# A change to a kernel

A Trainium2 kernel in Tile. Each change is traced through the code before it is run; then its result is given, and at the end why.

## The inputs

From the reference program:

~~~python
kernel_name = 'mk_cond_resid_d1_seqx_r2_0a40cd'
_drawn_inputs = setup_inputs
def setup_inputs(seed: int=0):
    np.random.seed(seed)
    _w = jnp.asarray
    def _rec_inputs():
        import jax
        import jax.numpy as jnp
        _rk = jax.random.key(seed)
        x = -0.000125 + 0.9999 * jax.random.normal(jax.random.fold_in(_rk, 1), (8, 512, 512), jnp.float32)
        _lenS = 512 - jax.random.randint(jax.random.fold_in(_rk, 7), (8,), 0, max(1, 512 // 4) + 1, jnp.int32)
        _lenS2 = 512 - jax.random.randint(jax.random.fold_in(_rk, 8), (8,), 0, max(1, 512 // 4) + 1, jnp.int32)
        cond_1024 = -0.00493535 + 1.00056 * jax.random.normal(jax.random.fold_in(_rk, 11), (8, 512), jnp.float32)
        return (x, cond_1024)
    x, cond_1024 = _rec_inputs()
    def _L0_cond_setup():
        import jax, jax.numpy as jnp
        import numpy as np
        INPUT_DIM = 512
        LATENT_DIM = 512
        key = jax.random.key(seed)
        ks = jax.random.split(key, 8)
        B, T = (64, 256)
        concat_dim = INPUT_DIM + LATENT_DIM
        s = lambda fan_in: 1.0 / np.sqrt(fan_in)
        return {'x': jax.random.normal(ks[0], (B, T, INPUT_DIM), dtype=jnp.float32), 'h0': jax.random.normal(ks[1], (B, LATENT_DIM), dtype=jnp.float32), 'w_W': jax.random.uniform(ks[2], (concat_dim, 2 * LATENT_DIM), jnp.float32, -s(concat_dim), s(concat_dim)), 'w_b': jax.random.uniform(ks[3], (2 * LATENT_DIM,), jnp.float32, -s(concat_dim), s(concat_dim)), 'wx_W': jax.random.uniform(ks[4], (INPUT_DIM, LATENT_DIM), jnp.float32, -s(INPUT_DIM), s(INPUT_DIM)), 'wx_b': jax.random.uniform(ks[5], (LATENT_DIM,), jnp.float32, -s(INPUT_DIM), s(INPUT_DIM)), 'wh_W': jax.random.uniform(ks[6], (LATENT_DIM, LATENT_DIM), jnp.float32, -s(LATENT_DIM), s(LATENT_DIM)), 'wh_b': jax.random.uniform(ks[7], (LATENT_DIM,), jnp.float32, -s(LATENT_DIM), s(LATENT_DIM))}
    _L0_cond_all = _L0_cond_setup()
    _L0_cond_in = {k: v for k, v in _L0_cond_all.items() if k in ('w_W', 'w_b', 'wx_W', 'wx_b', 'wh_W', 'wh_b')}
    del _L0_cond_all
    return {'x': x, 'cond_1024': cond_1024, 'L0_cond_w_W': _L0_cond_in['w_W'], 'L0_cond_w_b': _L0_cond_in['w_b'], 'L0_cond_wx_W': _L0_cond_in['wx_W'], 'L0_cond_wx_b': _L0_cond_in['wx_b'], 'L0_cond_wh_W': _L0_cond_in['wh_W'], 'L0_cond_wh_b': _L0_cond_in['wh_b']}
def setup_inputs(seed=0):
    import zlib
    import numpy as np
    out = dict(_drawn_inputs(seed))
    spreads = {}
    factors = {'L0_cond_w_b': 25.789, 'L0_cond_wx_b': 2.765, 'L0_cond_wh_b': 5.617}
    for name, (base, spread) in spreads.items():
        noise = np.random.default_rng([zlib.crc32(name.encode()), seed]).standard_normal(out[name].shape)
        drawn = base * np.exp(spread * noise) if base else spread * noise
        out[name] = jnp.asarray(drawn.astype(out[name].dtype))
    for name, factor in factors.items():
        out[name] = (out[name] * factor).astype(out[name].dtype)
    return out
~~~

## The kernel

This version passes the check below.

~~~python
from contextlib import ExitStack
import concourse.bass as bass
import concourse.tile as tile
from concourse import mybir
from concourse._compat import with_exitstack
F32 = mybir.dt.float32
BF16 = mybir.dt.bfloat16
AF = mybir.ActivationFunctionType
ALU = mybir.AluOpType
PSUM = bass.MemoryType.PSUM
P = 128
NQ = 4
GS = 4
B = 8
HU = 64
DVE_FILL = 23
IDLE = 4
LAST = 4
SYNC = mybir.DependencyInfo(mybir.DependencyClass.Sync, mybir.DependencyReason.DATA)
ORDER = "A0 A1 A2 A3 D0 D1 D2 D3 H2 H3"
FIRST = "A0 x A1 x A2 x A3 D0 D1 D2 D3 H0 H1 H2 H3"
BANKS = {"A": 256, "D": 128, "H": 64}
HALF = 192
WIDE = 384
SUMS = ((2,), (2,), (2, 1), (2, 1), (1,), (1, 3), (3,), (3, 3))
Q01, Q23 = slice(0, 64), slice(64, 128)
COLS = slice(64, 448)
SC = slice(128, 512)
XP = {"A": slice(0, 256), "X": slice(256, 384), "D": slice(384, 512), "H": slice(512, 576)}
@with_exitstack
def tile_cond_rnn_residual(
    ctx: ExitStack,
    tc: tile.TileContext,
    x: bass.AP,
    xh: bass.AP,
    wx_d: bass.AP,
    wa_d: bass.AP,
    wd_d: bass.AP,
    wd3_d: bass.AP,
    bias_d: bass.AP,
    out: bass.AP,
    TC: int,
):
    nc = tc.nc
    NCH = x.shape[0]
    T = NCH * TC
    NG = T // GS
    const = ctx.enter_context(tc.tile_pool(name="const", bufs=1))
    xin_p = ctx.enter_context(tc.tile_pool(name="xin", bufs=4))
    out_p = ctx.enter_context(tc.tile_pool(name="outp", bufs=3))
    work = ctx.enter_context(tc.tile_pool(name="work", bufs=4))
    psum = ctx.enter_context(tc.tile_pool(name="psum", bufs=1, space=PSUM))
    xins = {}
    NX = NQ * TC * B // 2
    head = const.tile([P, NX + NQ * B], F32, name="head")
    nc.scalar.dma_start(out=head, in_=xh)
    hin = head[:, NX:].rearrange("p (k b) -> p k b", k=NQ)
    def load_x(c, half=slice(0, 2)):
        if c < NCH:
            if c not in xins:
                xins[c] = xin_p.tile([P, 2, NQ, TC * B // 2], F32, tag="xin", name=f"xin_{c}")
            nc.sync.dma_start(
                out=xins[c][:, half], in_=x[c].rearrange("p (e k n) -> p e k n", e=2, k=NQ)[:, half]
            )
    def x_of(c, k, t, n):
        e, t = divmod(t, TC // 2)
        if c == 0 and e == 0:
            first = head[:, :NX].rearrange("p (k n) -> p k n", k=NQ)
            return first[:, k, t * B : (t + n) * B]
        return xins[c][:, e, k, t * B : (t + n) * B]
    rows4 = const.tile([P, 512], F32, name="rows4")
    nc.vector.memset(rows4, 0.0)
    nc.scalar.dma_start(out=rows4[0:128:32], in_=bias_d)
    wx = const.tile([P, NQ, NQ, 384], F32, name="wx")
    for k in range(NQ):
        nc.sync.dma_start(out=wx[:, k], in_=wx_d[k])
    wa = const.tile([P, NQ, NQ, 256], F32, name="wa")
    for k in range(NQ):
        nc.sync.dma_start(out=wa[:, k], in_=wa_d[k])
    wd = const.tile([P, NQ, NQ, 128], F32, name="wd")
    nc.sync.dma_start(out=wd[:, :3], in_=wd_d)
    nc.sync.dma_start(out=wd[:, 3], in_=wd3_d)
    load_x(0, 1)
    def pair(n, name, rows, slots):
        return const.tile([P, 2, rows, slots], F32, name=name).rearrange("p c n s -> p n c s")
    NH = 2 * GS
    hT = [[pair(n, f"hT{n}{i}", 32, 3) for i in range(NH)] for n in "AB"]
    md0 = [[pair(n, f"md0{n}{i}", 32, m) for i in range(2)] for n, m in (("A", 2), ("B", 3))]
    md1 = [[pair(n, f"md1{n}{i}", 32, m) for i in range(2)] for n, m in (("A", 2), ("B", 3))]
    hd0 = [[pair(n, f"hd0{n}{i}", B, 3) for i in range(2)] for n in "AB"]
    zeros = const.tile([P, 512], F32, name="zeros")
    nc.vector.memset(zeros, 0.0)
    none = const.tile([P, 128], BF16, name="none")
    nc.vector.memset(none, 0.0)
    ones = const.tile([P, NQ, 32], F32, name="ones")
    nc.vector.memset(ones, 0.0)
    for j in range(NQ):
        nc.vector.memset(ones[32 * j : 32 * j + 1, j], 1.0)
    nc.scalar.activation(const.tile([P, 1], F32, name="table"), zeros[:, :1], AF.Sigmoid)
    for n, t_ in enumerate(hd0[0] + hd0[1] + md0[0] + md0[1] + hT[0] + hT[1] + md1[1]):
        (nc.vector if n < DVE_FILL else nc.gpsimd).memset(t_, 0.0)
    for t_ in md0[1]:
        nc.gpsimd.memset(t_[:, :, :, 1], 1.0)
    for t_ in hd0[0] + hd0[1]:
        nc.gpsimd.memset(t_[:, :, :, 1], -1.0)
    idle = const.tile([P, IDLE], F32, name="idle")
    tw = [const.tile([P, 2, 2, WIDE], F32, name=f"tw{n}") for n in range(4)]
    sx = [[const.tile([P, 2, GS * B], F32, name=f"sx{n}{q}") for q in range(2)] for n in range(4)]
    step_bias = const.tile([P, HALF], F32, name="stepbias")
    xs = [const.tile([P, 576], F32, name=f"xs{n}") for n in range(2)]
    u2 = const.tile([P, WIDE], F32, name="u2")
    u3 = const.tile([P, WIDE], F32, name="u3")
    both = const.tile([P, WIDE], F32, name="both")
    def state(hf, i, slot=2):
        s = i % GS
        return hT[hf][i % NH][:, B * s : B * s + B, :, slot]
    ctx.enter_context(tc.manual_schedule())
    banks = [
        {n: psum.tile([P, w], F32, name=f"{n}{q}") for n, w in BANKS.items()}
        for q in range(2)
    ]
    xps = [psum.tile([P, 512], F32, name=f"xp{q}") for q in range(2)]
    def mm(out_, lhsT, rhs, start=False):
        nc.tensor.matmul(
            out_, lhsT, rhs, start=start, stop=False, skip_group_check=True
        )
    for t_ in list(banks[0].values()) + list(banks[1].values()):
        mm(t_, none, none[:, :1].broadcast_to([P, t_.shape[1]]), start=True)
    def warm():
        mm(xps[1], zeros[:, :128], zeros)
    mm(xps[1], zeros[:, :128], zeros, start=True)
    warm()
    mm(xps[0], ones.rearrange("p j m -> p (j m)"), rows4, start=True)
    bias = const.tile([P, 512], F32, name="bias")
    nc.vector.tensor_copy(bias, xps[0])
    for t_ in xs:
        nc.gpsimd.memset(t_[:, :64], 0.0)
        nc.gpsimd.tensor_copy(t_[:, 64:128], bias[:, :64])
        nc.gpsimd.tensor_copy(t_[:, 512:], bias[:, 448:])
    for hf in range(2):
        for slot in (0, 2):
            nc.vector.tensor_copy(
                state(hf, 0, slot), hin[:, 2 * hf : 2 * hf + 2].rearrange("p c b -> p b c")
            )
    written = {}
    def act(key, out_, in_, func, **kw):
        inst = nc.scalar.activation(out_, in_, func, **kw).ins
        if key in written:
            tc.declare_no_dep(inst, written[key], reason="ordered through VectorE")
        written[key] = inst
        return inst
    def seed(g):
        nc.scalar.copy(xps[g % 2][:, COLS], bias[:, COLS])
    def prefill(g):
        c, t0 = divmod(g * GS, TC)
        for k in range(NQ):
            for j in range(NQ):
                mm(
                    xps[g % 2][32 * j : 32 * j + 32, 64:448],
                    x_of(c, k, t0, GS),
                    wx[:, k, j, :],
                )
            yield
    def prefill_two():
        yield from prefill(2)
        yield from prefill(3)
    def source(g, c0, c1):
        return xs[g % 2][:, c0:c1] if g else xps[0][:, c0 - 64 : c1 - 64]
    def spread(g, names):
        for n in names:
            skip = 64 if n == "A" and not g else 0
            nc.scalar.copy(banks[g % 2][n][:, skip:], source(g, XP[n].start + skip, XP[n].stop))
    def turn_x(g, e):
        c0 = XP["X"].start + 32 * e
        nc.vector.transpose(md1[e // 2][g % 2][:, :, e % 2, 1 + e // 2], source(g, c0, c0 + 32))
    def wx_of(kh, nh):
        return wx[:, 2 * kh : 2 * kh + 2, 2 * nh : 2 * nh + 2]
    def x_half(o, n, kh):
        return x_of(o // 2, slice(2 * kh, 2 * kh + 2), 8 * (o % 2) + GS * n, GS)
    def weight_sum(n, k=slice(0, 2), j=slice(0, 2)):
        a, b = [
            (wx_of(0, 1), wx_of(0, 0)),
            (wx_of(1, 1), tw[0]),
            (wx_of(1, 1), wx_of(0, 1)),
            (wx_of(1, 0), tw[1]),
        ][n]
        at = (slice(0, P), k, j)
        nc.vector.tensor_tensor(tw[n][at], a[at], b[at], ALU.subtract)
    def x_sum(o, n):
        t_ = [q[o % 2] for q in sx]
        a, b, op = [
            (x_half(o, 1, 0), x_half(o, 1, 1), ALU.add),
            (t_[0], x_half(o, 0, 0), ALU.subtract),
            (x_half(o, 0, 0), x_half(o, 1, 0), ALU.subtract),
            (x_half(o, 0, 1), t_[1], ALU.subtract),
        ][n]
        nc.gpsimd.tensor_tensor(t_[n], a, b, op)
    def products(o):
        t_ = [q[o % 2] for q in sx]
        p1 = (0, x_half(o, 0, 0), wx_of(0, 0))
        p2 = (0, x_half(o, 0, 1), wx_of(1, 0))
        p3 = (0, t_[3], wx_of(1, 1))
        p4 = (1, x_half(o, 1, 1), tw[3])
        p6 = (0, t_[1], tw[1])
        p7 = (1, t_[2], tw[2])
        def pair(left, right, k, c0=0, c1=WIDE):
            for j in range(NQ):
                bank, lhs, rhs = left if j < 2 else right
                mm(
                    xps[bank][32 * j : 32 * j + 32, COLS.start + c0 : COLS.start + c1],
                    lhs[:, k],
                    rhs[:, k, j % 2, c0:c1],
                    start=right is p7 and k == 0 and j >= 2,
                )
        def shared(k):
            for j in range(NQ):
                c0 = HALF * (1 - j // 2)
                mm(
                    xps[j // 2][32 * j : 32 * j + 32, COLS.start : COLS.start + HALF],
                    t_[0][:, k],
                    tw[0][:, k, j % 2, c0 : c0 + HALF],
                )
        pair(p1, p7, 0)
        yield
        pair(p1, p7, 1)
        yield
        pair(p2, p6, 0)
        yield
        pair(p2, p6, 1)
        yield
        pair(p4, p3, 0, 0, 288)
        yield
        pair(p4, p3, 0, 288)
        shared(0)
        yield
        shared(1)
        pair(p4, p3, 1, 0, 96)
        yield
        pair(p4, p3, 1, 96)
        yield
    def take(it, n=None):
        while n is None or n > 0:
            if next(it, it) is it:
                return
            n = None if n is None else n - 1
    def x_side():
        for o in range(2, NG // 2):
            yield from products(o)
    seed(1)
    take(prefill(0))
    warm()
    later = x_side()
    first = {1: prefill(1), 2: prefill_two()}
    weight_sum(0)
    spread(0, "HDA")
    for e in range(NQ):
        turn_x(0, e)
    pool_done = {}
    summed = []
    for i in range(T):
        g, s = divmod(i, GS)
        c, t = divmod(i, TC)
        ps = banks[g % 2]
        if t == 0 and c > 0:
            load_x(c + 3)
        if t == 0:
            ot = out_p.tile([P, TC, NQ, B], F32, tag="ot", name=f"ot_{c}")
        for n in (ORDER if i else FIRST).split():
            if n == "x":
                take(first[1], 1)
                continue
            bank, k = n[0], int(n[1])
            hs = hT[k // 2][i % NH][:, :, k % 2, 2]
            to, w_ = {
                "A": (ps["A"], wa) if k < 2 else (ps["A"][:, 64:], wa[:, :, :, 64:]),
                "D": (ps["D"], wd),
                "H": (ps["H"], wa[:, :, :, :64]),
            }[bank]
            if bank == "A" and i == 0:
                to, w_ = xps[0][:, :HALF], wa[:, :, :, 64:]
            for j in range(NQ):
                mm(to[32 * j : 32 * j + 32, :], hs, w_[:, k, j])
        if 1 <= i < 4:
            take(first[2], 2 if i == 3 else 3)
        else:
            take(later if i else first[1], 1)
        rows = slice(B * s, B * s + B)
        def scan(c_, out_, d0, d1):
            return nc.vector.tensor_tensor_scan(
                *[t_[:, :, c_].rearrange("p n c s -> p (n c s)") for t_ in (out_, d0, d1)],
                0.0,
                ALU.mult,
                ALU.add,
            ).ins
        pa = ps["A"][:, HU:] if i else xps[0][:, :HALF]
        raw = {
            "h": (pa[:, :HU], ps["H"]),
            "z": (pa[:, HU : 2 * HU], ps["D"][:, :HU]),
            "r": (pa[:, 2 * HU :], ps["D"][:, HU:]),
        }
        def turned(n, hf):
            t_ = work.tile([P, 2, 32], F32, tag=f"t{n}{hf}", name=f"t{n}{hf}_{i}")
            inst = nc.vector.transpose(t_.rearrange("p c n -> p (c n)"), raw[n][hf]).ins
            return t_[:, :, rows], inst
        r_done = [None, None]
        h_done = [None, None]
        def turn_r(hf):
            tr, _ = turned("r", hf)
            r_done[hf] = act(
                ("r", hf, g % 2, s),
                md0[hf][g % 2][:, rows, :, 1 + hf].rearrange("p n c -> p c n"),
                tr,
                AF.Sigmoid,
            )
        def turn_h(hf):
            inst = nc.vector.transpose(
                md1[hf][g % 2][:, :, :, hf].rearrange("p n c -> p c n"), raw["h"][hf]
            ).ins
            h_done[hf] = inst
            if hf == 0 and i + 1 - NH in pool_done:
                tc.add_manual_dep(inst, pool_done[i + 1 - NH].name, SYNC)
        def turn_z(hf):
            tz, _ = turned("z", hf)
            inst = nc.vector.memset(idle[:, IDLE - 2 + hf : IDLE - 1 + hf], 0.0).ins
            tc.add_manual_dep(inst, h_done[hf].name, SYNC)
            act(
                ("zc", hf, i % 2),
                hd0[hf][i % 2][:, :, :, 2].rearrange("p n c -> p c n"),
                tz,
                AF.Sigmoid,
                scale=-1.0,
            )
        def turn_part():
            nc.vector.transpose(md1[1][g % 2][:, :, :, 0].rearrange("p n c -> p c n"), ps["A"][:, :HU])
        ms = [
            work.tile([P, 2, B, 2 + hf], F32, tag=f"m{hf}", name=f"m{hf}_{i}").rearrange("p c n s -> p n c s")
            for hf in range(2)
        ]
        def memory(hf, q):
            c_ = slice(q, q + 1)
            scan(c_, ms[hf], md0[hf][g % 2][:, rows], md1[hf][g % 2][:, rows])
            act(("n", hf, q, i % NH), state(hf, i, 1)[:, :, c_], ms[hf][:, :, c_, 1 + hf], AF.Tanh)
        def update(hf, q):
            s1 = (i + 1) % GS
            new = hT[hf][(i + 1) % NH][:, B * s1 : B * s1 + B]
            return scan(slice(q, q + 1), new, hd0[hf][i % 2], hT[hf][i % NH][:, rows])
        turn_r(0)
        turn_h(0)
        turn_z(0)
        memory(0, 0)
        memory(0, 1)
        if i:
            turn_part()
        turn_r(1)
        update(0, 0)
        turn_h(1)
        turn_z(1)
        if i == 0:
            seed(2)
        memory(1, 0)
        update(0, 1)
        if i == T - 1:
            nc.gpsimd.tensor_tensor(
                ot[:, t, :2, :].rearrange("p c n -> p n c"),
                x_of(c, slice(0, 2), t, 1).rearrange("p c n -> p n c"),
                state(0, T),
                ALU.add,
            )
        memory(1, 1)
        update(1, 0)
        update(1, 1)
        for hf in range(2):
            act(("h", hf, (i + 1) % NH), state(hf, i + 1, 0), state(hf, i + 1), AF.Copy)
        if i < 3:
            load_x(i + 1)
        o, u = divmod(i, 2 * GS)
        nxt, two = o + 1 < NG // 2, o + 2 < NG // 2
        if i == 0:
            nc.scalar.copy(xs[1][:, SC], xps[1][:, COLS])
            spread(1, "H")
            turn_x(1, 0)
        add_ = nc.vector.tensor_tensor
        if u == 3 and o and nxt:
            add_(xs[0][Q23, SC], xps[0][Q23, COLS], both[Q23], ALU.add)
        elif u == 7 and two:
            nc.vector.tensor_copy(xs[0][Q01, SC], xps[0][Q01, COLS])
        elif u == 0 and o and nxt:
            add_(u3[Q23], xps[1][Q23, COLS], u2[Q23], ALU.add)
        ahead = 2 * o + (1 if u < 3 else 2 if u < 7 else 3)
        if ahead < NG:
            turn_x(ahead, (u + 1) % GS)
        lo = slice(COLS.start, COLS.start + HALF)
        if u == 0:
            spread(2 * o + 1, "D")
            if o and nxt:
                nc.scalar.copy(xps[0][Q01, lo], step_bias[Q01])
                nc.scalar.copy(xps[1][Q23, lo], step_bias[Q23])
        elif u == 1:
            spread(2 * o + 1, "A")
            if o == 0:
                seed(3)
        elif u == 2:
            if o == 0:
                nc.scalar.copy(xs[0][:, SC], xps[0][:, COLS])
            elif nxt:
                nc.scalar.copy(both[Q23, HALF:], xps[0][Q01, lo])
                nc.vector.tensor_copy(both[Q23, :HALF], xps[1][Q23, lo])
            if two:
                nc.scalar.copy(xps[0][Q01, COLS], bias[Q01, COLS])
        elif u == 3:
            if o == 0:
                nc.scalar.copy(xs[1][:, SC], xps[1][:, COLS])
            if two:
                x_sum(o + 2, 2)
        elif u == 4 and nxt:
            if o:
                add_(xs[1][Q01, SC], xps[1][Q01, COLS], u3[Q23], ALU.add)
            spread(2 * o + 2, "A")
            if two:
                x_sum(o + 2, 0)
        elif u == 5 and nxt:
            if o:
                add_(xs[1][Q23, SC], u3[Q23], both[Q23], ALU.add)
            if two:
                nc.scalar.copy(xps[0][Q23, COLS], xps[0][Q01, COLS])
                x_sum(o + 2, 1)
            spread(2 * o + 2, "D")
        elif u == 6 and nxt:
            spread(2 * o + 2, "H")
            if two:
                nc.vector.memset(xps[1][Q01, COLS], 0.0)
                x_sum(o + 2, 3)
        elif u == 7 and nxt:
            if two:
                nc.scalar.copy(u2[Q23], xps[0][Q23, COLS])
            spread(2 * o + 3, "H")
        if i < len(SUMS):
            for n in SUMS[i]:
                weight_sum(n, *divmod(summed.count(n), 2))
                summed.append(n)
        if i == 4:
            for to, c_ in ((Q01, slice(256, 448)), (Q23, slice(64, 256))):
                nc.vector.tensor_tensor(step_bias[to], bias[Q23, c_], bias[Q01, c_], ALU.subtract)
        for n in range(IDLE - 2):
            nc.vector.memset(idle[:, n : n + 1], 0.0)
        def add(hf, engine):
            return engine.tensor_tensor(
                ot[:, t, 2 * hf : 2 * hf + 2, :].rearrange("p c n -> p n c"),
                x_of(c, slice(2 * hf, 2 * hf + 2), t, 1).rearrange("p c n -> p n c"),
                state(hf, i + 1),
                ALU.add,
            ).ins
        def store(t0):
            n = NQ * B
            nc.sync.dma_start(
                out=out[c][:, n * t0 : n * (t + 1)],
                in_=ot[:, t0 : t + 1].rearrange("p t k b -> p (t k b)"),
            )
        if i == T - 1:
            add(1, nc.vector)
            store(TC - LAST)
            continue
        for hf in (1, 0):
            pool_done[i + 1] = add(hf, nc.gpsimd)
        if c == NCH - 1:
            if t == TC - LAST - 1:
                store(0)
        elif t == TC - 1:
            store(0)
            xins.pop(c)
_OUTS = [((8, 512, 512), "float32")]
def kernel(**inputs):
    import numpy as _np
    import concourse.bacc as _bacc
    import concourse.tile as _tile
    from concourse import mybir as _mybir
    from concourse.bass_utils import run_bass_kernel_spmd as _run
    f = {k: _np.ascontiguousarray(v) for k, v in inputs.items()}
    x = f["x"]
    Bn, T, D = x.shape
    TC = 16
    NCH = T // TC
    c_ = _np.ascontiguousarray
    def units(a):
        a = a.reshape((4, 4, 32) + a.shape[1:])
        a = _np.moveaxis(a, 1, 2)
        return a.reshape((128, 4) + a.shape[3:])
    w, wxm, whm = f["L0_cond_w_W"], f["L0_cond_wx_W"], f["L0_cond_wh_W"]
    wb_, wxb, whb = f["L0_cond_w_b"], f["L0_cond_wx_b"], f["L0_cond_wh_b"]
    def quads(a):
        return a.reshape(-1, 4, 128)
    def cat(*parts):
        return _np.concatenate([quads(a)[:, :, u] for a, u in parts], 2)
    half_a, half_b, both = slice(0, 64), slice(64, 128), slice(0, 128)
    r, z = w[:, :512], w[:, 512:]
    def chunks(a):
        return c_(units(a).swapaxes(0, 1))
    wx_d = chunks(cat((z[:D], half_a), (r[:D], half_a), (wxm, both), (z[:D], half_b), (r[:D], half_b)))
    wa_d = chunks(cat((whm, half_b), (whm, half_a), (z[D:], half_a), (r[D:], half_a)))
    wd = units(cat((z[D:], half_b), (r[D:], half_b)))
    wd_d, wd3_d = c_(wd[:, :3]), c_(wd[:, 3])
    rb, zb = wb_[:512], wb_[512:]
    bias_d = c_(
        cat((whb, half_a), (zb, half_a), (rb, half_a), (wxb, both), (zb, half_b), (rb, half_b), (whb, half_b))[0]
    )
    xd = units(_np.moveaxis(x, 2, 0))
    xd = xd.reshape(128, 4, Bn, NCH, 2, TC // 2).transpose(3, 0, 4, 1, 5, 2)
    xd = c_(xd).reshape(NCH, 128, 4 * TC * Bn)
    h0 = units(f["cond_1024"].T).reshape(128, 4 * Bn)
    xh_d = c_(_np.concatenate([xd[0, :, : 2 * TC * Bn], h0], 1))
    nc = _bacc.Bacc("TRN2", target_bir_lowering=False, num_devices=1)
    arrays, args = {}, []
    for name, a in (
        ("x", xd), ("xh", xh_d), ("wx", wx_d), ("wa", wa_d), ("wd", wd_d), ("wd3", wd3_d), ("bias", bias_d),
    ):
        arrays[f"in_{name}_dram"] = a
        args.append(
            nc.dram_tensor(f"in_{name}_dram", a.shape, _mybir.dt.from_np(a.dtype), kind="ExternalInput").ap()
        )
    args.append(nc.dram_tensor("out_0_dram", xd.shape, _mybir.dt.float32, kind="ExternalOutput").ap())
    with _tile.TileContext(nc) as tc:
        tile_cond_rnn_residual(tc, *args, TC)
    o = _run(nc, [arrays], core_ids=[0]).results[0]["out_0_dram"]
    o = o.reshape(NCH, 4, 32, TC, 4, Bn).transpose(5, 0, 3, 1, 4, 2)
    return c_(o).reshape(Bn, T, D)
~~~

## The check

Each version is built for the chip and then run in the instruction-level simulator with its race detector on. The run must end, and the outputs must be finite and agree with the reference within bounds. A version can fail by a data race, a semaphore race, a deadlock, NaN or inf, wrong values, a read of memory that it has not written, or a refusal by the build. The simulator fills memory that was never written with NaN and refuses most reads of bytes that still belong to an earlier tile. Tile gives a tile its slot at its first write; tiles of one tag take their slots in the order in which the code first writes them, while other ready work may be reordered; a deadlock over slots is found when the kernel is built.

## Change 1, to the kernel above

~~~diff
--- before.py
+++ after.py
@@ -210,7 +210,7 @@
                     xps[bank][32 * j : 32 * j + 32, COLS.start + c0 : COLS.start + c1],
                     lhs[:, k],
                     rhs[:, k, j % 2, c0:c1],
-                    start=right is p7 and k == 0 and j >= 2,
+                    start=right is p7 and k == 0 and c0 == 0 and j >= 2,
                 )
         def shared(k):
             for j in range(NQ):
@@ -220,24 +220,28 @@
                     t_[0][:, k],
                     tw[0][:, k, j % 2, c0 : c0 + HALF],
                 )
-        pair(p1, p7, 0)
-        yield
-        pair(p1, p7, 1)
+        pair(p1, p7, 0, 0, 128)
+        if o > 2:
+            yield
+        pair(p1, p7, 0, 128)
+        pair(p1, p7, 1, 0, 64)
+        yield
+        pair(p1, p7, 1, 64)
         yield
         pair(p2, p6, 0)
         yield
         pair(p2, p6, 1)
         yield
-        pair(p4, p3, 0, 0, 288)
-        yield
-        pair(p4, p3, 0, 288)
+        pair(p4, p3, 0, 0, 320)
+        yield
+        pair(p4, p3, 0, 320)
         shared(0)
+        pair(p4, p3, 1, 0, 64)
         yield
         shared(1)
-        pair(p4, p3, 1, 0, 96)
-        yield
-        pair(p4, p3, 1, 96)
-        yield
+        pair(p4, p3, 1, 64, 192)
+        yield
+        pair(p4, p3, 1, 192)
     def take(it, n=None):
         while n is None or n > 0:
             if next(it, it) is it:
@@ -293,20 +297,15 @@
                 ALU.add,
             ).ins
         pa = ps["A"][:, HU:] if i else xps[0][:, :HALF]
-        raw = {
-            "h": (pa[:, :HU], ps["H"]),
-            "z": (pa[:, HU : 2 * HU], ps["D"][:, :HU]),
-            "r": (pa[:, 2 * HU :], ps["D"][:, HU:]),
-        }
+        raw = {"h": (pa[:, :HU], ps["H"]), "z": (pa[:, HU : 2 * HU],), "r": (pa[:, 2 * HU :],)}
         def turned(n, hf):
             t_ = work.tile([P, 2, 32], F32, tag=f"t{n}{hf}", name=f"t{n}{hf}_{i}")
             inst = nc.vector.transpose(t_.rearrange("p c n -> p (c n)"), raw[n][hf]).ins
             return t_[:, :, rows], inst
-        r_done = [None, None]
         h_done = [None, None]
         def turn_r(hf):
             tr, _ = turned("r", hf)
-            r_done[hf] = act(
+            act(
                 ("r", hf, g % 2, s),
                 md0[hf][g % 2][:, rows, :, 1 + hf].rearrange("p n c -> p c n"),
                 tr,
@@ -319,10 +318,7 @@
             h_done[hf] = inst
             if hf == 0 and i + 1 - NH in pool_done:
                 tc.add_manual_dep(inst, pool_done[i + 1 - NH].name, SYNC)
-        def turn_z(hf):
-            tz, _ = turned("z", hf)
-            inst = nc.vector.memset(idle[:, IDLE - 2 + hf : IDLE - 1 + hf], 0.0).ins
-            tc.add_manual_dep(inst, h_done[hf].name, SYNC)
+        def sigma_z(hf, tz):
             act(
                 ("zc", hf, i % 2),
                 hd0[hf][i % 2][:, :, :, 2].rearrange("p n c -> p c n"),
@@ -330,6 +326,23 @@
                 AF.Sigmoid,
                 scale=-1.0,
             )
+        def settle(hf):
+            inst = nc.vector.memset(idle[:, IDLE - 2 + hf : IDLE - 1 + hf], 0.0).ins
+            tc.add_manual_dep(inst, h_done[hf].name, SYNC)
+        def turn_z(hf):
+            tz, _ = turned("z", hf)
+            settle(hf)
+            sigma_z(hf, tz)
+        def turn_rz():
+            t_ = work.tile([P, 4, 32], F32, tag="trz", name=f"trz_{i}")
+            nc.vector.transpose(t_.rearrange("p c n -> p (c n)"), ps["D"])
+            act(
+                ("r", 1, g % 2, s),
+                md0[1][g % 2][:, rows, :, 2].rearrange("p n c -> p c n"),
+                t_[:, 2:, rows],
+                AF.Sigmoid,
+            )
+            sigma_z(1, t_[:, :2, rows])
         def turn_part():
             nc.vector.transpose(md1[1][g % 2][:, :, :, 0].rearrange("p n c -> p c n"), ps["A"][:, :HU])
         ms = [
@@ -351,14 +364,14 @@
         memory(0, 1)
         if i:
             turn_part()
-        turn_r(1)
+        turn_rz()
         update(0, 0)
         turn_h(1)
-        turn_z(1)
+        update(0, 1)
+        settle(1)
         if i == 0:
             seed(2)
         memory(1, 0)
-        update(0, 1)
         if i == T - 1:
             nc.gpsimd.tensor_tensor(
                 ot[:, t, :2, :].rearrange("p c n -> p n c"),
~~~

### Trace

1. Hunks in order.
 - `pair`: `start` gains `c0 == 0`. This touches the flags on `xps[1]`, partitions 64 to 127.
 - `products`: pieces are recut at 128, 64, 320 and 192 columns. A yield is added under `if o > 2`, and the yield after the last piece is gone.
 - `raw`: the second halves of "z" and "r" are dropped, and so is `r_done`.
 - `turn_z` is split into `settle` and `sigma_z`.
 - `turn_rz` is new. It uses tag "trz", shape [128, 4, 32], from `ps["D"]`.
 - Loop body: `turn_rz()` replaces `turn_r(1)`, `update(0, 1)` moves ahead of `settle(1)` and `memory(1, 0)`, and `turn_z(1)` goes.

2. Start flags. Does the recut leave one start per bank and quadrant? For k=0, columns 0 to 128, j=2 and j=3 each set start on `xps[1]`. The Trainium skill's PSUM page says this clears the written bits of the whole 2 KiB bank on the quadrants written, and not the data. The following `pair(p1, p7, 0, 128)` has c0=128, so it has no start. It finds clear bits and overwrites. `pair(p1, p7, 1, 0, 64)` has c0=0 but k=1, so it also has no start and accumulates on columns already written by k=0. j=2 and j=3 lie in separate quadrants, so neither clears the other. The flags are sound.

3. Column coverage.
 - p1/p7, k=0: 0..128 and 128..384. k=1: 0..64 and 64..384.
 - p4/p3, k=0: 0..320 and 320..384. k=1: 0..64, 64..192 and 192..384.
 - `shared(0)` and `shared(1)` each occur once.

 Every product is covered exactly once.

4. Pacing for o=2. `take(later, 1)` runs at i=4 and after, near the top of each step.
 - i=4: p1/p7 k=0 whole, and k=1 columns 0..64 (no yield between, since o is 2).
 - i=5: k=1 columns 64 on.
 - i=6: p2/p6 k=0.
 - i=7: p2/p6 k=1.
 - i=8: p4/p3 k=0 columns 0..320.
 - i=9: the rest of k=0, `shared(0)`, and k=1 columns 0..64.
 - i=10: `shared(1)` and columns 64..192, then yield.
 - i=11: `pair(p4, p3, 1, 192)`. `products(2)` then returns without a yield.

 `yield from products(o)` in `x_side` therefore moves on to o=3 inside the same `next` call. It issues `pair(p1, p7, 0, 0, 128)` and stops at `if o > 2: yield`. The period stays 8, but the first slice of products(o+1) now lands at u=3 instead of u=4.

5. Does that earlier slice destroy accumulators still in use? At i=11 it writes `xps[0]` partitions 0 to 63 and `xps[1]` partitions 64 to 127, columns 64..192. The seed `nc.scalar.copy(xps[0][Q01, COLS], bias[Q01, COLS])` is at u=2, i=10. It precedes the slice, after `both` had read `xps[0][Q01, lo]`. The old `xps[1][Q23]` was last read at u=2 by `nc.vector.tensor_copy(both[Q23, :HALF], xps[1][Q23, lo])`. The read of `xps[0][Q23]` at u=3 concerns other quadrants. PSUM contents survive the move.

6. Are the operands of the earlier slice ready? p1 takes `x_half(3, 0, 0)`, which is chunk 1, loaded by `load_x(i + 1)` at i=0. p7 is `(1, t_[2], tw[2])` with `t_ = [q[o % 2] for q in sx]`, so for o=3 it reads `sx[2][1]`. `tw[2]` is complete after i=3 from `SUMS`.

 Who writes `sx[2][1]`? Only `x_sum(o', 2)` with odd o' does. The sole call for n=2 is in the branch `elif u == 3:` under `if two: x_sum(o + 2, 2)`. Body o=0 at i=3 calls x_sum(2, 2), which writes `sx[2][0]`. Body o=1 at i=11 calls x_sum(3, 2), the first write of `sx[2][1]`.

7. Order inside step 11. `take(later if i else first[1], 1)` stands directly after the A, D and H matmuls. The branch `elif u == 3` stands much later, after the updates and copies. So the matmuls with `lhs[:, k]` equal to `sx[2][1][:, 0]` are traced before `nc.gpsimd.tensor_tensor(t_[n], a, b, op)`. No initial memset covers `sx`: the memset list holds `hd0`, `md0`, `hT` and `md1` only. Tile adds no dependency that makes a read wait for a write that comes after it in the code. With `manual_schedule` the code's order stands on each engine in any case.

 In the passing version the first read was at i=12, one step after the write, so the pacing there kept this ordered. The new boundary breaks it. This is a read of never-written SBUF at i=11.

8. Could `if o > 2` avoid it? No: only o=2 escapes, as its slice is at i=4, after the write at i=3, with or without that yield. For o=3 the slice is exactly the one pulled back. For o=4 at i=19 it would read `sx[2][0]` holding the o=2 difference, giving stale values in columns 0..128, k=0. That is a second effect of the same cause, met later.

9. Other sums.
 - p6 reads `sx[1]` at u=6, and x_sum(…, 1) is at u=5.
 - `sx[3]` is written at u=6 and read at u=0.
 - `sx[0]` is written at u=4 and read by `shared` at u=1.

 These hold for o=3 too: u=4 finishes k=0, u=5 runs k=1 from column 64, and u=6 begins p2/p6.

10. `turn_rz`. The source is `ps["D"]`, 128 columns: z in 0..64 and r in 64..128, as `wd` is concatenated. The transposed tile [128, 128] gives blocks 0 and 1 for z and 2 and 3 for r. `t_[:, 2:, rows]` goes to `md0[1]` slot 2, matching the old `1 + hf`. `t_[:, :2, rows]` goes to `hd0[1]`. One PSUM input and an fp32 SBUF output suit VectorE. Tag "trz" takes 4 × 512 bytes and replaces "tr1" and "tz1" at 4 × 256 each, so space is unchanged.

11. `update(0, 1)` moved up. It reads `hd0[0]`, written by `turn_z(0)`'s Sigmoid, and column 1 of `hT[0]`, whose slot 1 comes from `memory(0, 1)`'s Tanh. Both are traced earlier. `settle(1)` uses `h_done[1]`, set by `turn_h(1)` two lines before, so the name is bound.

12. Weighing. The gate rewrite and the start flags hold. The recut matmul stream reads `sx[2][1]` at i=11 ahead of its first write, on every schedule. That is met before any stale value at i=19 and before any output comparison. The forecast is a read of unwritten memory. NaN in the outputs would be the consequence if that read were let through.

Verdict before the run: it reads memory that it has not written, or goes out of bounds (chance of passing: 4 in 100).

### Result

The version read memory that it had not written, or went out of bounds.

~~~text
RuntimeError: Attempt to read data for sbuf tensor sx21_172 (id: 54) accessed memory that's uninitialized
~~~

## Trying a fix

Steps 6 and 7 found this fault: `sx21` in the message is `sx[2][1]`, read at i=11 by the first slice of products(3) ahead of `x_sum(3, 2)`. The repair issues that sum at u=2, one step earlier, and keeps the recut matmul stream.

~~~diff
--- before.py
+++ after.py
@@ -421,9 +421,8 @@
             if two:
                 nc.scalar.copy(xps[0][Q01, COLS], bias[Q01, COLS])
+                x_sum(o + 2, 2)
         elif u == 3:
             if o == 0:
                 nc.scalar.copy(xs[1][:, SC], xps[1][:, COLS])
-            if two:
-                x_sum(o + 2, 2)
         elif u == 4 and nxt:
             if o:
~~~

At i=10 `x_sum(3, 2)` writes `sx[2][1]` before the read at i=11; later odd and even bodies keep the same order. The buffer's previous products finished reading it in the preceding body, and chunk 1 is requested at i=0, before the earliest sum at i=2. No tile is added. What remains is a hidden fault in the pacing or in `turn_rz`; the PSUM order at u=2 and u=3 checks out, so a pass is likely. Chance of passing: 88 in 100.

The patched version passed the check.

The run confirms the forecast: the message is gone and the values agree, though the patched version was not run on a chip. The patch cures the order and keeps the change; only the sums for `sx[2]` move, to u=2. The `elif u == 1` branch would also do, by the code. One forecast clause is false, "finished reading it in the preceding body": products(3) last reads `sx[2][1]` at i=13, two bodies before `x_sum(5, 2)` at i=26.

## Why change 1 failed

The rule comes from the code's order: Tile by itself does not make a read placed before the first write wait for it. Before the change, eight yields at i=4 to i=11 kept `products(3)` out of the step that writes its operand.

A chip would be harmed: the matmul would multiply leftover SBUF bytes, and from i=19 the difference left by `x_sum` for o − 2 (not run).

The trace in hindsight. The forecast was right, and by the real cause. Step 4 decided it by counting yields across the join of the two `products` calls, and steps 6 and 7 by placing the writer in the same step. Those three hold, and the message confirms the tensor.

The second effect in step 8, stale `sx[2][0]` at i=19, was not run. In the patched version `x_sum(4, 2)` comes at i=18, so it cannot arise. The patched version keeps the flags, the recut columns and `turn_rz`, and its pass agrees with steps 2, 3, 10 and 11 in the simulator, though no hunk was tested alone.

To carry over. When yields are added or removed in a generator that is drained one slice per step, recount which step each slice lands in, across the join to the next call, and check that each operand's writer stands before that step's `take`.
